# A change to a kernel

A Trainium2 kernel in Tile. Each change is traced through the code before it is run; then its result is given, and at the end why.

## The inputs

From the reference program:

~~~python
kernel_name = 'mk_gnn_preln_d1_gnn_r8_bad59f'
def setup_inputs(seed: int=0):
    np.random.seed(seed)
    _w = jnp.asarray
    def _rec_inputs():
        import jax
        import jax.numpy as jnp
        _gk = jax.random.key(seed)
        x = -0.0003713 + 1 * jax.random.normal(jax.random.fold_in(_gk, 1), (12500, 256), jnp.float32)
        src = jax.random.randint(jax.random.fold_in(_gk, 2), (200000,), 0, 12500, jnp.int32)
        dst = jnp.minimum((12500 * jax.random.uniform(jax.random.fold_in(_gk, 3), (200000,)) ** 2.0).astype(jnp.int32), 99999)
        _o = jnp.argsort(dst, stable=True)
        src = src[_o]
        dst = dst[_o]
        return (x, src, dst)
    x, src, dst = _rec_inputs()
    def _L0_gnn_setup():
        import jax, jax.numpy as jnp
        import numpy as np
        N, HID, HEADS = (6250, 256, 8)
        D = HID // HEADS
        E = 100000
        def _gnn_layer(x, edge_index, Wq, bq, Wk, bk, Wv, bv, Wskip, bskip, gamma, beta):
            n = x.shape[0]
            src, dst = (edge_index[0], edge_index[1])
            q = (x @ Wq + bq).reshape(n, HEADS, D)
            k = (x @ Wk + bk).reshape(n, HEADS, D)
            v = (x @ Wv + bv).reshape(n, HEADS, D)
            logits = jnp.einsum('ehd,ehd->eh', q[dst], k[src]) / jnp.sqrt(jnp.float32(D))
            seg_max = jax.ops.segment_max(logits, dst, num_segments=n)
            expv = jnp.exp(logits - seg_max[dst])
            denom = jax.ops.segment_sum(expv, dst, num_segments=n)
            attn = expv / denom[dst]
            agg = jax.ops.segment_sum(attn[:, :, None] * v[src], dst, num_segments=n)
            out = agg.reshape(n, HID) + (x @ Wskip + bskip)
            h = jax.nn.gelu(out, approximate=False)
            y = x + h
            mu = jnp.mean(y, axis=-1, keepdims=True)
            var = jnp.var(y, axis=-1, keepdims=True)
            return (y - mu) / jnp.sqrt(var + 1e-05) * gamma + beta
        key = jax.random.key(seed)
        ks = jax.random.split(key, 12)
        s = 0.02
        x = jax.random.normal(ks[0], (N, HID), dtype=jnp.float32)
        edge_index = jax.random.randint(ks[1], (2, E), 0, N, dtype=jnp.int64)
        Wq = jax.random.normal(ks[2], (HID, HID), dtype=jnp.float32) * s
        bq = jnp.zeros((HID,), dtype=jnp.float32)
        Wk = jax.random.normal(ks[3], (HID, HID), dtype=jnp.float32) * s
        bk = jnp.zeros((HID,), dtype=jnp.float32)
        Wv = jax.random.normal(ks[4], (HID, HID), dtype=jnp.float32) * s
        bv = jnp.zeros((HID,), dtype=jnp.float32)
        Wskip = jax.random.normal(ks[5], (HID, HID), dtype=jnp.float32) * s
        bskip = jnp.zeros((HID,), dtype=jnp.float32)
        gamma = jnp.ones((HID,), dtype=jnp.float32)
        beta = jnp.zeros((HID,), dtype=jnp.float32)
        return {'x': x, 'edge_index': edge_index, 'Wq': Wq, 'bq': bq, 'Wk': Wk, 'bk': bk, 'Wv': Wv, 'bv': bv, 'Wskip': Wskip, 'bskip': bskip, 'gamma': gamma, 'beta': beta}
    _L0_gnn_all = _L0_gnn_setup()
    _L0_gnn_in = {k: v for k, v in _L0_gnn_all.items() if k in ('Wq', 'bq', 'Wk', 'bk', 'Wv', 'bv', 'Wskip', 'bskip', 'gamma', 'beta')}
    del _L0_gnn_all
    return {'x': x, 'src': src, 'dst': dst, 'L0_gnn_Wq': _L0_gnn_in['Wq'], 'L0_gnn_bq': _L0_gnn_in['bq'], 'L0_gnn_Wk': _L0_gnn_in['Wk'], 'L0_gnn_bk': _L0_gnn_in['bk'], 'L0_gnn_Wv': _L0_gnn_in['Wv'], 'L0_gnn_bv': _L0_gnn_in['bv'], 'L0_gnn_Wskip': _L0_gnn_in['Wskip'], 'L0_gnn_bskip': _L0_gnn_in['bskip'], 'L0_gnn_gamma': _L0_gnn_in['gamma'], 'L0_gnn_beta': _L0_gnn_in['beta']}
~~~

## The kernel

This version passes the check below. Parts that the changes do not touch are left out, as marked.

~~~python
import math
from contextlib import ExitStack
import concourse.bass as bass
import concourse.tile as tile
from concourse import mybir
from concourse._compat import with_exitstack
from concourse.bass import ds
from concourse.masks import make_identity
F32 = mybir.dt.float32
BF16 = mybir.dt.bfloat16
I32 = mybir.dt.int32
AF = mybir.ActivationFunctionType
OP = mybir.AluOpType
# ... lines 14 to 17 left out
P = 128
HEADS = 8
# ... lines 20 to 22 left out
S = 8
K = 3
CH = K * P
# ... lines 26 to 39 left out
def gnn_kernel(ctx: ExitStack, tc: tile.TileContext, x, src, dst, Wq, bq, Wk, bk, Wv, bv,
               Wskip, bskip, gamma, beta, out):
    nc = tc.nc
    N, HID = x.shape
    E = src.shape[0]
    D = HID // HEADS
    KC = HID // P
    SUMS = HEADS * (D + 1)
# ... lines 48 to 75 left out
    def pieces(b3, b, scale, places=range(2)):
        with tc.tile_pool(name="pcs", bufs=1) as pool:
# ... lines 78 to 83 left out
            nc.vector.tensor_scalar(left[:, 0, :], left[:, 0, :], scale, None, op0=OP.mult)
# ... lines 85 to 90 left out
            nc.vector.tensor_scalar(left[:, 0, :], t[:, 0, :], own[:, 1:2], None, op0=OP.mult)
            for i in (1, 2):
                nc.vector.tensor_scalar(own[:, 1:2], own[:, 0:1], float(i), None,
                                        op0=OP.is_equal)
                nc.vector.scalar_tensor_tensor(left[:, 0, :], t[:, i, :], own[:, 1:2],
                                               left[:, 0, :], op0=OP.mult, op1=OP.add)
# ... lines 97 to 114 left out
    def project(between):
# ... lines 116 to 123 left out
        with tc.tile_pool(name="proj_c", bufs=1) as cpool, \
                tc.tile_pool(name="proj", bufs=2) as pool, \
                tc.tile_pool(name="proj_ps", bufs=2, space=PSUM) as psum:
# ... lines 127 to 146 left out
            def prepare(g):
# ... lines 148 to 166 left out
                last = nc.vector.scalar_tensor_tensor(nr[:, :, 0], mv[:, :, 0], -1.0, nr[:, :, 1],
                                                      op0=OP.mult, op1=OP.mult)
# ... lines 169 to 174 left out
            for g, (b0, n) in enumerate(zip(starts, sizes)):
# ... lines 176 to 179 left out
                if g == 3:
# ... lines 181 to 184 left out
                    nc.vector.tensor_scalar(w_q, w_q, qscale, None, op0=OP.mult)
# ... lines 186 to 211 left out
    def queries(q_tab):
        with tc.tile_pool(name="qry", bufs=2) as pool, \
                tc.tile_pool(name="qry_ps", bufs=2, space=PSUM) as psum:
            for b in range(NBLK):
                h = pool.tile([P, HID], F32, name="h_q")
                nc.sync.dma_start(h, h_tab[b * P:(b + 1) * P, :])
                hT, _ = transposed(pool, psum, h)
# ... lines 219 to 226 left out
    def finish(pool, psum, n, xt, sums, weights, h, b_s, bet, o):
# ... lines 228 to 233 left out
        for b in range(n):
            hT, _ = transposed(pool, psum, h[:, b, :])
# ... lines 236 to 245 left out
        nc.vector.scalar_tensor_tensor(nm, mean, -1.0, rstd, op0=OP.mult, op1=OP.mult)
# ... lines 247 to 253 left out
    NST = -(-(LEN + LEN // 128) // (CH - 1))
    KL = next(n for n in range(1, K + 1)
# ... lines 256 to 263 left out
    idx = pl.tile([P, S, K, NST], I32, name="idx")
# ... lines 265 to 271 left out
    with tc.tile_pool(name="pln", bufs=1) as pool, tc.tile_pool(name="pln_e", bufs=1) as ep, \
            tc.tile_pool(name="pln_ps", bufs=1, space=PSUM) as psum:
# ... lines 274 to 281 left out
    with tc.If(fits > 0) as branch:
        table = dram.tile([S, NT, SUMS], F32, name="table")
# ... lines 284 to 286 left out
    with branch.Else():
        gtab = dram.tile([NP + P, SUMS + HEADS], F32, name="gtab")
# ... lines 289 to 291 left out
        with tc.tile_pool(name="gfin", bufs=2) as pool, \
                tc.tile_pool(name="gfin_c", bufs=1) as cpool, \
                tc.tile_pool(name="gfin_ps", bufs=2, space=PSUM) as psum:
# ... lines 295 to 298 left out
            for b0 in range(0, NBLK, NB):
                xt = pool.tile([P, NB, HID], F32, name="x_f")
                sums = pool.tile([P, NB, SUMS], F32, name="sums")
# ... lines 302 to 311 left out
                for t, tab, w in ((sums, gtab, SUMS), (h, h_tab, HID)):
# ... lines 313 to 344 left out
def early_rows(tc, pool, psum, src, n, NST, ident, late):
# ... lines 346 to 348 left out
    nc.sync.dma_start(rows_i, bass.AP(tensor=src.tensor,
                                      offset=src.offset + EARLY * STEP + (K - 1) * P - 1,
# ... lines 351 to 353 left out
    ps = psum.tile([P, K, NST], F32, name="ps_i")
# ... lines 355 to 358 left out
def gather_early(nc, pool, x, at, x_early):
    n, _, HID = x_early.shape
# ... lines 361 to 371 left out
def make_plan(tc, pool, ep, psum, src, dst, N, LEN, NST, SLACK, NT, dram, ident, flag, idx, d0_row,
# ... lines 373 to 441 left out
    for s in range(S):
        ps = psum.tile([P, K, NST], F32, name="ps_i")
        for j in range(K):
# ... lines 445 to 492 left out
    nc.vector.tensor_scalar(lead, lead, -1.0, float(P - 1), op0=OP.mult, op1=OP.add)
# ... lines 494 to 498 left out
    nc.vector.tensor_scalar(full, done, float(P), None, op0=OP.is_ge)
# ... lines 500 to 510 left out
    nc.vector.tensor_tensor_scan(gvu[:, 0], one, more_b, 0.0, op0=OP.mult, op1=OP.add)
    nc.vector.tensor_sub(done, done, gvu[:, 0])
    nc.vector.tensor_sub(lead, nn[:, :S], lead)
    nc.vector.scalar_tensor_tensor(gvu[:, 1].rearrange("o (t s) -> o t s", s=S), done3, float(P),
                                   lead[:, None, :].to_broadcast([1, NST, S]), op0=OP.mult,
# ... lines 516 to 534 left out
    for i in (1, 2):
        nc.vector.scalar_tensor_tensor(tmp, num, k[:, 2:3], wide[:, i], op0=OP.is_equal,
                                       op1=OP.mult)
# ... lines 538 to 544 left out
    nc.vector.scalar_tensor_tensor(k[:, 3:4], k[:, 0:1], float(P), k[:, 3:4], op0=OP.mult,
# ... lines 546 to 548 left out
    nc.vector.scalar_tensor_tensor(k[:, 6:7], k[:, 6:7], float(NT), k[:, 5:6], op0=OP.mult,
# ... lines 550 to 559 left out
    nc.vector.tensor_scalar(due, due, FIN_RATE, None, op0=OP.mult)
# ... lines 561 to 583 left out
    nc.vector.tensor_scalar(real, real, -PAD, PAD, op0=OP.mult, op1=OP.add)
# ... lines 585 to 590 left out
    nc.vector.tensor_scalar(pen[:, :, 1:CH], pen[:, :, 1:CH], BIG, -BIG, op0=OP.mult,
# ... lines 592 to 627 left out
    nc.vector.tensor_scalar(flag[:, 0:1], w2[:, 5:6], -1.0, 1.0, op0=OP.mult, op1=OP.add)
def make_near(tc, near, near_n, late):
    nc = tc.nc
    wide = S * WN
    with tc.tile_pool(name="near", bufs=1) as pool:
# ... lines 633 to 645 left out
        for out, cols in ((near, wide), (near_n, near_n.shape[1])):
# ... lines 647 to 671 left out
            nc.vector.tensor_scalar(n, n, -2.0, None, op0=OP.mult)
            acc = n
            nc.vector.tensor_scalar(acc, n, pick[:, 2:3], pick[:, 0:1], op0=OP.mult, op1=OP.add)
            nc.vector.tensor_scalar(acc, acc, pick[:, 1:2], None, op0=OP.add)
            for r, t in ((3, sq), (4, low)):
                nc.vector.scalar_tensor_tensor(acc, t, pick[:, r:r + 1], acc, op0=OP.mult,
# ... lines 678 to 680 left out
            if cols < wide:
                ends = pool.tile([6 * S, 1], F32, name="near_e")
                nc.vector.tensor_sub(ends, pick[:, 3:4], pick[:, 5:6])
                for a, w in ((0, WNN), (P, WN)):
                    first = slice(a, a + 4 * w, w)
                    nc.vector.tensor_scalar(out[:, first], grp[:, first], ends, None,
                                            op0=OP.mult)
def walk_streams(tc, N, HID, NST, KL, many, ident, idx, d0_row, slot_row, near, near_n, e_tab, pen_tab, h_tab,
# ... lines 689 to 692 left out
    SUMS = HID + HEADS
    D = HID // HEADS
# ... lines 695 to 701 left out
        before = latest.get(ins.ins.engine)
# ... lines 703 to 711 left out
    class Pair:
# ... lines 713 to 715 left out
        def places(self):
            self.sums = self.pool.tile([P, 2, SUMS], F32, name="sums")
# ... lines 718 to 745 left out
            self.keep(nc.vector.tensor_mul(
                self.o.rearrange("p b (h d) -> p b h d", h=HEADS),
                self.sums[:, :, HEADS:].rearrange("p b (h d) -> p b h d", h=HEADS),
                self.den[:, :, :, None].to_broadcast([P, 2, HEADS, D])))
        def skip(self):
            self.ps = self.ps_o()
            self.keep(nc.tensor.matmul(self.ps, one_row, b_s3, start=True, stop=False,
                                       skip_group_check=True))
            for b in range(2):
                for c in range(KC):
                    self.keep(nc.tensor.matmul(self.ps[:, b, :], self.hT[:, b, c, :], w_s[:, c, :],
                                               start=False, stop=False, skip_group_check=True))
        def add(self):
            for b in range(2):
                self.keep(nc.tensor.matmul(self.ps[:, b, :], ident, self.o[:, b, :], start=False,
                                           stop=True, skip_group_check=True))
        def gelu(self):
            self.keep(nc.scalar.activation(self.g, self.ps, AF.Gelu))
        def stats(self):
            self.keep(nc.vector.tensor_add(self.g, self.g, self.h))
            st = self.pool.tile([P, 2, 6], F32, name="st")
            self.mv = self.pool.tile([P, 2, 2], F32, name="mv" + self.own, bufs=self.depth)
            for b in range(2):
                self.keep(nc.vector.bn_stats(st[:, b, :], self.g[:, b, :]))
            for b in range(2):
                self.keep(nc.vector.bn_aggr(self.mv[:, b, :], st[:, b, :]))
        def root(self):
            self.rstd = self.pool.tile([P, 2], F32, name="rstd" + self.own, bufs=self.depth)
            self.keep(nc.scalar.activation(self.rstd, self.mv[:, :, 1], AF.Sqrt, bias=eps))
        def factors(self):
            self.nm = self.pool.tile([P, 2], F32, name="nm" + self.own, bufs=self.depth)
            self.keep(nc.vector.reciprocal(self.rstd, self.rstd))
            self.keep(nc.vector.scalar_tensor_tensor(self.nm, self.mv[:, :, 0], -1.0, self.rstd,
                                                     op0=OP.mult, op1=OP.mult))
        def normal(self):
            for b in range(2):
                self.keep(nc.scalar.activation(self.g[:, b, :], self.g[:, b, :], AF.Identity,
                                               scale=self.rstd[:, b:b + 1],
                                               bias=self.nm[:, b:b + 1]))
        def shifted(self):
            self.xb = hot_ps.tile([P, 2, HID], F32, name="ps_hot")
            self.keep(nc.tensor.matmul(self.xb, one_row, b_o3, start=True, stop=False,
                                       skip_group_check=True))
            for b in range(2):
                self.keep(nc.tensor.matmul(self.xb[:, b, :], ident, self.x[:, b, :], start=False,
                                           stop=True, skip_group_check=True))
        def scale(self):
            self.keep(nc.vector.tensor_mul(self.g, self.g,
                                           gam[:, None, :].to_broadcast([P, 2, HID])))
            self.keep(nc.vector.tensor_add(self.y, self.g, self.xb))
        def store(self, b):
            if b == 0 and not self.own:
                self.nodes = loaded(slot_row[0:1, self.m, 0:2], N - P)
            self.keep(nc.sync.dma_start(out[ds(self.nodes[b], P), :], self.y[:, b, :]))
    class Last(Pair):
        own, depth = "_l", 4
        def __init__(self, pool, m, room, ps_h, ps_o, keep):
            Pair.__init__(self, pool, m, ps_h, ps_o, keep)
            self.room = room
        def places(self):
            room = self.room
            self.sums = room[:, :2 * SUMS].rearrange("p (b d) -> p b d", b=2)
            self.x = room[:, 2 * SUMS:2 * SUMS + 2 * HID].rearrange("p (b d) -> p b d", b=2)
            self.h = room[:, 2 * SUMS + 2 * HID:2 * SUMS + 4 * HID].rearrange(
                "p (b d) -> p b d", b=2)
            self.o = self.g = self.sums[:, :, HEADS:]
            self.y = self.x
        def fetch_rows(self):
            self.places()
            self.nodes = loaded(slot_row[0:1, self.m, 0:2], N - P)
            for b, node in enumerate(self.nodes):
                self.keep(nc.sync.dma_start(self.x[:, b, :], x[ds(node, P), :]))
                self.keep(nc.sync.dma_start(self.h[:, b, :], h_tab[ds(node, P), :]))
        def find_sums(self):
            self.rows = loaded(slot_row[0:1, self.m, 2:4], S * NT - P)
        def fetch_sums(self):
            for b, row in enumerate(self.rows):
                self.keep(nc.sync.dma_start(self.sums[:, b, :], tab[ds(row, P), :]))
    rest = []
    with ExitStack() as es:
# ... lines 826 to 832 stand in the diff
        work = pool_of("work", 2)
        fin = pool_of("fin", 2)
        qe_ps = pool_of("qe_ps", 2, space=PSUM)
        hot_ps = pool_of("hot_ps", 2, space=PSUM)
        xt_ps = pool_of("xt_ps", 1, space=PSUM)
        ag_ps = pool_of("ag_ps", 1, space=PSUM)
        ones = one.tile([P, 1], F32, name="ones")
        nc.vector.memset(ones, 1.0)
        low0 = one.tile([SH, 1], F32, name="low0")
        nc.vector.memset(low0, -BIG)
        wden = []
        for i in range(2):
            t = one.tile([P, S, HEADS], F32, name=f"wden{i}")
            nc.vector.memset(t, 1.0)
            wden.append(t)
        def nodes(c):
            return loaded(d0_row[0:1, c * S:(c + 1) * S], N - 1)
        dummy = one.tile([1, 2], F32, name="dummy")
        nc.vector.memset(dummy, 1.0)
        def table_of(function):
            keep(nc.scalar.activation(dummy[:, 1:2], dummy[:, 0:1], function))
        def tiles_of(c):
            return KL if c == NST - 1 else K
        step = [dict() for _ in range(NST + 3)]
        def where(s):
            return (0, NARROW[s], WNN) if s in NARROW else (s // 2 - 1, s % 2 * WN, WN)
        def prefetch(c):
            g = step[c]
            g["et"] = early.tile([6 * S, CH], BF16, name="et")
            keep(nc.sync.dma_start(g["et"], e_tab[c]))
        def penalties(c):
            g = step[c]
            g["pen"] = early.tile([P, CH + 1], F32, name="pen", bufs=2)
            keep(nc.sync.dma_start(g["pen"], bass.AP(
                tensor=pen_tab.tensor, offset=pen_tab.offset + c * 2 * S * (CH + 1),
                ap=[[CH + 1, 2 * S], [0, HEADS], [1, CH + 1]])))
        def windows(c):
            hw = step[c]["hw"] = hold.tile([P, 3, HID], F32, name="hw")
            for s, node in enumerate(nodes(c)):
                i, at, w = where(s)
                keep(nc.sync.dma_start(hw[at:at + w, i, :], h_tab[ds(node, w), :]))
        def turn_windows(c, part):
            g = step[c]
            tiles = (range(1), range(1, 3))[part]
            ps = hot_ps.tile([P, 2, KC, P], F32, name="ps_hot")[:, :len(tiles)]
            for b, i in enumerate(tiles):
                for k in range(KC):
                    keep(nc.tensor.transpose(ps[:, b, k, :], g["hw"][:, i, k * P:(k + 1) * P],
                                             ident))
            g["hwT"] = hold.tile([P, 2, KC, P], F32, name="hwT", bufs=1)[:, :len(tiles)]
            keep(nc.scalar.copy(g["hwT"], ps))
        def queries(c, part):
            g = step[c]
            if part == 0:
                g["qw"] = hold.tile([P, 3, HID], F32, name="qw")
            tiles = (slice(0, 1), slice(1, 3))[part]
            n = tiles.stop - tiles.start
            ps = hot_ps.tile([P, 2, HID], F32, name="ps_hot")[:, :n]
            keep(nc.tensor.matmul(ps, one_row, b_q3[:, :n], start=True, stop=False,
                                  skip_group_check=True))
            for b in range(n):
                for k in range(KC):
                    keep(nc.tensor.matmul(ps[:, b, :], g["hwT"][:, b, k, :], w_q[:, k, :],
                                          start=False, stop=k == KC - 1, skip_group_check=True))
            keep(nc.scalar.copy(g["qw"][:, tiles, :], ps))
        def gather(c, j):
            t = gath.tile([P, S, KV], F32, name="kv")
            for s in range(1 if is_early(c) and j == K - 1 else 0, S):
                nc.gpsimd.indirect_dma_start(
# ... lines 902 to 912 stand in the diff
            if is_early(c):
                step[c]["xe"] = hold.tile([P, HID], F32, name="xe")
                keep(nc.sync.dma_start(step[c]["xe"], x_early[c - EARLY]))
        def early_stats(c):
            g = step[c]
            st = hold.tile([P, 6], F32, name="st_e")
            g["mv"] = hold.tile([P, 2], F32, name="mv_e")
            g["rs"] = hold.tile([P, 2], F32, name="rs_e")
            keep(nc.vector.bn_stats(st, g["xe"]))
            keep(nc.vector.bn_aggr(g["mv"], st))
        def early_root(c):
            g = step[c]
            keep(nc.scalar.activation(g["rs"][:, 0:1], g["mv"][:, 1:2], AF.Sqrt, bias=eps))
        def early_normal(c):
            g = step[c]
            keep(nc.vector.reciprocal(g["rs"][:, 0:1], g["rs"][:, 0:1]))
            keep(nc.vector.scalar_tensor_tensor(g["rs"][:, 1:2], g["mv"][:, 0:1], -1.0,
                                                g["rs"][:, 0:1], op0=OP.mult, op1=OP.mult))
            keep(nc.scalar.activation(g["xe"], g["xe"], AF.Relu, scale=g["rs"][:, 0:1],
                                      bias=g["rs"][:, 1:2]))
        def early_turn(c):
            g = step[c]
            ps = hot_ps.tile([P, 2, KC, P], F32, name="ps_hot")[:, 0]
            for k in range(KC):
                keep(nc.tensor.transpose(ps[:, k, :], g["xe"][:, k * P:(k + 1) * P], ident))
            g["xT"] = hold.tile([P, KC, P], F32, name="xT_e", bufs=1)
            keep(nc.scalar.copy(g["xT"], ps))
        def early_project(c):
            g = step[c]
            ps = hot_ps.tile([P, 2 * HID], F32, name="ps_hot")
            keep(nc.tensor.matmul(ps, one_row, b_kv3.rearrange("o b d -> o (b d)"), start=True,
                                  stop=False, skip_group_check=True))
            for k in range(KC):
                keep(nc.tensor.matmul(ps, g["xT"][:, k, :], w_kv[:, k, :], start=False,
                                      stop=k == KC - 1, skip_group_check=True))
            keep(nc.scalar.copy(g["kv"][K - 1][:, 0, :], ps))
        def hot_e(c, i):
            if i == 0:
                step[c]["to_e"] = hot.tile([P, S // 2, CH], F32, name="to_e")
            ps = hot_ps.tile([P, S * WN], F32, name="ps_hot")
            keep(nc.tensor.matmul(ps[:, :CH], near[:, i * P:(i + 1) * P], step[c]["et"],
                                  start=True, stop=True))
            keep(nc.scalar.activation(step[c]["to_e"][:, i, :], ps[:, :CH], AF.Relu, scale=-1.0,
                                      bias=ones))
        def hot_n(c, j):
            n = near_n.shape[1]
            if j == 0:
                step[c]["to_n"] = hot.tile([P, K, n], F32, name="to_n", bufs=1)
            ps = hot_ps.tile([P, S * WN], F32, name="ps_hot")[:, :n]
            keep(nc.tensor.matmul(ps, step[c]["et"][:, j * P:(j + 1) * P], near_n, start=True,
                                  stop=True))
            keep(nc.scalar.activation(step[c]["to_n"][:, j, :], ps, AF.Relu, scale=-1.0,
                                      bias=ones))
        def spread(c, j, half):
            g = step[c]
            ps = qe_ps.tile([P, 2, 2, HID], F32, name="ps_qe")
            for a in range(2):
                for b in range(2):
                    r = slice(b * WN, (b + 1) * WN)
                    keep(nc.tensor.matmul(ps[:, b, a, :],
                                          g["to_e"][r, 2 * half + a, j * P:(j + 1) * P],
                                          g["qw"][r, (half + a) * half, :], start=True, stop=True))
            g["qe", half] = ps
        def times(c, j, half):
            g = step[c]
            k = g["kv"][j][:, 4 * half:4 * half + 4, :HID].rearrange("p (a b) d -> p a b d", a=2)
            keep(nc.vector.tensor_tensor(k, g["qe", half].rearrange("p b a d -> p a b d"), k,
                                         op=OP.mult))
        def total(c, j):
            g = step[c]
            if j == 0:
                g["L"] = work.tile([P, K, SH], F32, name="L")
            keep(nc.vector.tensor_reduce(g["L"][:, j, :].rearrange("p (s h) -> p s h", s=S),
                                         g["kv"][j][:, :, :HID].rearrange(
                                             "p s (h d) -> p s h d", h=HEADS),
                                         AX.X, OP.add))
        def turn(c, j):
            g = step[c]
            if j == 0:
                g["xt"] = xt_ps.tile([P, 512], F32, name="ps_x")
            keep(nc.tensor.transpose(g["xt"][:SH, j * P:(j + 1) * P], g["L"][:, j, :], ident))
            if j == 0:
                keep(nc.scalar.copy(g["xt"][:SH, 0:1],
                                    low0 if c == 0 else step[c - 1]["M"][:, CH - 1:]))
        def maxima(c):
            g = step[c]
            n = tiles_of(c) * P
            X, R, pen = g["xt"][:SH, :n], g["xt"][SH:, :n], g["pen"]
            M = g["M"] = work.tile([SH, CH], F32, name="M")[:, :n]
            W = g["W"] = work.tile([SH, CH], F32, name="W", bufs=1)[:, :n]
            keep(nc.vector.tensor_tensor_scan(R, pen[:SH, :n], X, -BIG, op0=OP.add, op1=OP.max))
            keep(nc.vector.tensor_tensor_scan(mirrored(M, 0, n), mirrored(pen[SH:, :], 1, n),
                                              mirrored(R, 0, n), -BIG, op0=OP.add, op1=OP.max))
            keep(nc.vector.tensor_tensor(W, X, M, op=OP.subtract))
            keep(nc.scalar.activation(W, W, AF.Exp))
        def turn_back(c):
            g = step[c]
            g["w"] = g["xt"][:, :K * SH].rearrange("p (k n) -> p k n", k=K)
            for j in range(tiles_of(c)):
                keep(nc.tensor.transpose(g["w"][:, j, :], g["W"][:, j * P:(j + 1) * P],
# ... lines 1013 to 1019 stand in the diff
                                    g["w"][:, j, :].rearrange("p (s h) -> p s h", s=S)))
        def weigh(c, j):
            g = step[c]
            t = g["vw"][j]
            wj = g["w"][:, j, :].rearrange("p (s h) -> p s h", s=S)
            keep(nc.vector.tensor_tensor(
                t[:, :, HEADS:].rearrange("p s (h d) -> p s h d", h=HEADS),
                wj[:, :, :, None].to_broadcast([P, S, HEADS, D]),
                t[:, :, HEADS:].rearrange("p s (h d) -> p s h d", h=HEADS), op=OP.mult))
            if j == 0:
                keep(nc.vector.tensor_tensor(t[:, :, :HEADS], wj, wden[c % 2], op=OP.mult))
        def add_up(c, i, tiles=range(K)):
            g = step[c]
            streams = [s for s in range(S) if where(s)[0] == i]
            if tiles[0] == 0:
                g["ps", i] = (hot_ps.tile([P, 2 * HID], F32, name="ps_hot")
                              if i == 1 or i == 2 and c > NST - 3 else
                              ag_ps.tile([P, 2 * HID], F32, name="ps_a"))[:, :SUMS]
            ps = g["ps", i]
            for j in tiles:
                for s in streams:
                    _, at, w = where(s)
                    keep(nc.tensor.matmul(ps[at:at + w, :],
                                          g["to_n"][:, j, i * P + at:i * P + at + w],
                                          g["vw"][j][:, s, :], start=j == 0,
                                          stop=j == tiles_of(c) - 1, skip_group_check=True))
            if tiles[-1] < tiles_of(c) - 1:
                return
            if i == 0:
                g["sums"] = work.tile([P, 3, SUMS], F32, name="sums_w", bufs=1)
                g["nodes"] = nodes(c)
            keep(nc.scalar.copy(g["sums"][:, i, :], ps))
            if c + 1 < NST:
                for s in streams:
                    at = where(s)[1]
                    keep(nc.scalar.copy(step[c + 1]["kv"][0][0:1, s, HID - HEADS:],
                                        ps[at:at + 1, :]))
            for s in streams:
                _, at, w = where(s)
                keep(nc.sync.dma_start(table[s, ds(g["nodes"][s], USED[w]), :],
                                       g["sums"][at + 1:at + 1 + USED[w], i, :]))
        due = {}
        for m in range(NPAIR):
            due.setdefault(min(NST, FIN_FIRST + m * FIN_RATE // 32), []).append(m)
        assert all(len(ms) == 1 for c, ms in due.items() if c < NST)
        rest = due.get(NST - 1, []) + due.get(NST, [])
        extra = [m for m in rest if m >= SURE]
        rest = [m for m in rest if m < SURE]
        prefetch(0)
        penalties(0)
        windows(0)
        prefetch(1)
        penalties(1)
        for c in range(2):
            for j in range(tiles_of(c)):
                gather(c, j)
            if c == 0:
                windows(1)
                prefetch(2)
        early_fetch(2)
        for i in range(S // 2):
            hot_e(0, i)
        for c in range(2):
            for part in range(2):
                turn_windows(c, part)
                queries(c, part)
            if c == 0:
                windows(2)
                for half in range(2):
                    spread(0, 0, half)
        for i in range(S // 2):
            hot_e(1, i)
        for j in range(K - 1):
            for half in range(2):
                times(0, j, half)
                spread(0, j + 1, half)
            total(0, j)
            if j == 0:
                nc.vector.memset(step[0]["kv"][0][0:1, :, HID - HEADS:], 0.0)
            turn(0, j)
        assert len(rest) <= 4
        lasts, banks = [], {}
        def room(i):
            if i % 2 == 0:
                room.tile = gath.tile([P, S, KV], F32, name="kv").rearrange("p s d -> p (s d)")
            half = S * KV // 2
            return room.tile[:, i % 2 * half:i % 2 * half + half]
        def bank(i):
            def get():
                if i % 2 == 0:
                    banks[i // 2] = qe_ps.tile([P, 2, 2, HID], F32, name="ps_qe")
                return banks[i // 2][:, i % 2]
            return get
        def last(i):
            if i < len(rest):
                lasts.append(Last(fin, rest[i], room(i),
                                  lambda: hot_ps.tile([P, 2, KC, P], F32, name="ps_hot"),
                                  bank(i), keep))
                lasts[i].fetch_rows()
        pair = before = None
        for c in range(NST - 1):
            pair_next = None
            if c in due:
                pair_next = Pair(fin, due[c][0],
                                 lambda: hot_ps.tile([P, 2, KC, P], F32, name="ps_hot"),
# ... lines 1125 to 1131 stand in the diff
                early_normal(c + 1)
            if before:
                before.factors()
                before.normal()
            for half in range(2):
                times(c, K - 1, half)
                spread(c + 1, 0, half)
                hot_n(c, half)
            total(c, K - 1)
            hot_n(c, 2)
            if before:
                before.shifted()
            turn(c, K - 1)
            if before:
                before.scale()
                before.store(0)
            if pair:
                pair.turn()
                pair.divisors()
                pair.skip()
            if is_early(c + 1):
                early_turn(c + 1)
            if c + 2 < NST:
                turn_windows(c + 2, 0)
            maxima(c)
            turn_back(c)
            weights(c)
            for half in range(2):
                times(c + 1, 0, half)
                spread(c + 1, 1, half)
            total(c + 1, 0)
            if pair:
# ... lines 1164 to 1169 stand in the diff
                before.store(1)
            if c == NST - 2:
                for i in range(4):
                    last(i)
            if pair:
                pair.add()
            if c + 2 < NST:
                queries(c + 2, 0)
            if pair:
                pair.gelu()
            if is_early(c + 1):
                early_project(c + 1)
            if c + 2 < NST:
                turn_windows(c + 2, 1)
                hot_e(c + 2, 0)
                queries(c + 2, 1)
# ... lines 1186 to 1191 stand in the diff
                table_of(AF.Sqrt)
            add_up(c, 0, range(K - 1, K))
            if c + 2 < NST:
                penalties(c + 2)
            if c + 3 < NST:
                prefetch(c + 3)
            early_fetch(c + 3)
# ... lines 1199 to 1205 stand in the diff
            if is_early(c + 2):
                early_stats(c + 2)
            if pair:
                pair.stats()
            if is_early(c + 2):
                early_root(c + 2)
            if pair:
                pair.root()
            if pair or is_early(c + 2):
                table_of(AF.Exp)
            for half in range(2):
                times(c + 1, 1, half)
                if tiles_of(c + 1) == K:
                    spread(c + 1, K - 1, half)
            total(c + 1, 1)
            if tiles_of(c + 1) < K:
                turn(c + 1, 1)
            if tiles_of(c + 1) == K:
                turn(c + 1, 1)
            before, pair = pair, pair_next
            if c > 1:
                step[c - 2] = None
        c = NST - 1
        for j in range(tiles_of(c)):
            if tiles_of(c) == K and j < 2:
                times(c, K - 1, j)
            hot_n(c, j)
            if tiles_of(c) == K and j == 1:
                total(c, K - 1)
        if tiles_of(c) == K:
            turn(c, K - 1)
        maxima(c)
        if pair:
            table_of(AF.Gelu)
            pair.divisors()
            pair.divide()
        if before:
            before.factors()
        turn_back(c)
        weights(c)
        weigh(c, 0)
        if pair:
            pair.add()
            pair.gelu()
        if before:
            before.normal()
            before.shifted()
        for p in lasts[:1]:
            p.turn()
        for j in range(1, tiles_of(c) - 1):
            weigh(c, j)
        for i in range(3):
            add_up(c, i, range(tiles_of(c) - 1))
        weigh(c, tiles_of(c) - 1)
        for p in lasts:
            p.find_sums()
        for i in range(3):
            add_up(c, i, range(tiles_of(c) - 1, tiles_of(c)))
        for p in lasts[:1]:
            p.skip()
        if before:
            before.scale()
        for p in lasts:
            p.fetch_sums()
        if pair:
            pair.stats()
            pair.root()
            pair.factors()
            pair.normal()
            pair.shifted()
            pair.scale()
            table_of(AF.Gelu)
        for p in lasts[1:]:
            p.turn()
            p.skip()
        for p in (before, pair):
            if p:
                p.store(0)
                p.store(1)
        for p in lasts:
# ... lines 1286 to 1313 left out
def walk_partitions(tc, src, dst, N, NP, HID, ident, flag, q_tab, kv_tab, table, dram):
# ... lines 1315 to 1317 left out
    D = HID // HEADS
    SUMS = HID + HEADS
    ROW = SUMS + HEADS
# ... lines 1321 to 1331 left out
    with tc.tile_pool(name="zero", bufs=1) as pool:
# ... lines 1333 to 1339 left out
        nc.vector.memset(first0[:, :SUMS], 0.0)
        nc.vector.memset(first0[:, SUMS:], -BIG)
# ... lines 1342 to 1348 left out
    with tc.tile_pool(name="prep", bufs=1) as pool:
# ... lines 1350 to 1361 left out
        nc.vector.scalar_tensor_tensor(d, first, own, d, op0=OP.mult, op1=OP.add)
        nc.vector.scalar_tensor_tensor(slot[:, :C - 1], same[:, 1:], float(OFF), d[:, :C - 1],
                                       op0=OP.mult, op1=OP.add)
# ... lines 1365 to 1369 left out
    gath = walk.enter_context(tc.tile_pool(name="gath", bufs=3))
# ... lines 1371 to 1373 left out
    def gather(c):
        qt = gath.tile([P, T, HID], F32, name="qt")
        kvt = gath.tile([P, T, KV], F32, name="kvt")
        for j in range(T):
            t = c * T + j
            for o, tab, idx in ((qt, q_tab, dst_i), (kvt, kv_tab, src_i)):
                nc.gpsimd.indirect_dma_start(
                    out=o[:, j, :], out_offset=None, in_=tab[:, :],
                    in_offset=bass.IndirectOffsetOnAxis(ap=idx[:, t:t + 1], axis=0))
        loaded[c] = (qt, kvt)
    for c in range(min(2, NCHUNK)):
        gather(c)
    prev_m = prev_a = None
    scatters = []
    for c in range(NCHUNK):
        if c + 2 < NCHUNK:
            gather(c + 2)
# ... lines 1391 to 1415 left out
        if c:
            nc.vector.tensor_mul(heads(A[:, 0, :SUMS]), heads(prev_a[:, T, :SUMS]),
                                 W[:, :, 0:1].to_broadcast([P, HEADS, D + 1]))
        else:
            nc.vector.memset(A[:, 0, :SUMS], 0.0)
        a4 = A[:, 1:, :SUMS].rearrange("p t (h d) -> p t h d", h=HEADS)
# ... lines 1422 to 1426 left out
        nc.scalar.copy(A[:, 1:, SUMS:], M[:, :, 1:].rearrange("p h t -> p t h"))
        for j in range(T):
            t = c * T + j
            nc.vector.scalar_tensor_tensor(A[:, j + 1, :SUMS], A[:, j, :SUMS], same[:, t:t + 1],
                                           A[:, j + 1, :SUMS], op0=OP.mult, op1=OP.add)
# ... lines 1432 to 1440 left out
    with tc.tile_pool(name="mrg", bufs=1) as pool, \
            tc.tile_pool(name="mrg_ps", bufs=1, space=PSUM) as psum:
# ... lines 1443 to 1459 left out
        nc.vector.tensor_scalar(pen, eq, BIG, -BIG, op0=OP.mult, op1=OP.add)
        best = pool.tile([P, 2, 2, HEADS], F32, name="best")
        wide = pool.tile([P, HEADS, P], F32, name="wide")
        for j in range(2):
            mT = psum.tile([P, HEADS, P], F32, name="ps_m")
            for h in range(HEADS):
                nc.tensor.transpose(mT[:, h, :],
                                    part[j][:, SUMS + h:SUMS + h + 1].to_broadcast([P, P]), ident)
# ... lines 1468 to 1472 left out
        scaled = pool.tile([P, 2, SUMS], F32, name="scaled")
        for i in range(2):
            nc.vector.tensor_max(fac[:, i], best[:, i, 0], best[:, i, 1])
            nc.vector.tensor_sub(fac[:, i], part[i][:, SUMS:], fac[:, i])
        nc.scalar.activation(fac, fac, AF.Exp)
        for i in range(2):
            nc.vector.tensor_mul(heads(scaled[:, i]), heads(part[i][:, :SUMS]),
# ... lines 1480 to 1487 left out
        before = pool.tile([P, 2, P], F32, name="before")
# ... lines 1489 to 1493 left out
        nc.vector.scalar_tensor_tensor(where, prior, float(OFF), label, op0=OP.mult, op1=OP.add)
        where_i = pool.tile([P, 2], I32, name="where_i")
        nc.vector.tensor_copy(where_i, where)
        for i in range(2):
            ps = psum.tile([P, SUMS], F32, name=f"ps_sum{i}")
# ... lines 1499 to 1501 left out
            nc.vector.tensor_copy(row[:, :SUMS], ps)
            nc.vector.memset(row[:, SUMS:], 0.0)
# ... lines 1504 to 1508 left out
def sort_edges(tc, src_i, dst_i, sorted_d, ident, nblk):
    nc = tc.nc
    C = dst_i.shape[1]
    with tc.tile_pool(name="srt", bufs=1) as one, tc.tile_pool(name="srt2", bufs=2) as two, \
            tc.tile_pool(name="srt_ps", bufs=1, space=PSUM) as psum:
# ... lines 1514 to 1547 left out
        with tc.For_i(0, C, 1) as i:
            _, _, ps = one_hot(i)
# ... lines 1550 to 1557 left out
        nc.vector.tensor_tensor_scan(cum, ones[:, :nblk], tot, 0.0, op0=OP.mult, op1=OP.add)
        nc.vector.tensor_sub(cum, cum, tot)
        nc.vector.tensor_add(base, cum, ps_a)
        with tc.For_i(0, C, 1) as i:
# ... lines 1562 to 1575 left out
            nc.vector.scalar_tensor_tensor(scr[:, 1], ps_t[:, 1, :], dcol, below,
                                           op0=OP.is_equal, op1=OP.mult)
# ... lines 1578 to 1612 left out
~~~

## The check

Each version is built for the chip and then run in the instruction-level simulator with its race detector on. The run must end, and the outputs must be finite and agree with the reference within bounds. A version can fail by a data race, a semaphore race, a deadlock, NaN or inf, wrong values, a read of memory that it has not written, or a refusal by the build. The simulator fills memory that was never written with NaN and refuses most reads of bytes that still belong to an earlier tile. Tile gives a tile its slot at its first write; tiles of one tag take their slots in the order in which the code first writes them, while other ready work may be reordered; a deadlock over slots is found when the kernel is built.

## Change 1, to the kernel above

~~~diff
--- before.py
+++ after.py
@@ -826,7 +826,7 @@
         def pool_of(name, bufs, **kw):
             return es.enter_context(tc.tile_pool(name=name, bufs=bufs, **kw))
         one = pool_of("wk1", 1)
-        gath = pool_of("gath", 7)
+        gath = pool_of("gath", 6)
         early = pool_of("early", 3)
         hold = pool_of("hold", 2)
         hot = pool_of("hot", 2)
@@ -902,11 +902,9 @@
                     out=t[:, s, :], out_offset=None, in_=kv_tab[:, :],
                     in_offset=bass.IndirectOffsetOnAxis(ap=idx[:, s, j, c:c + 1], axis=0))
             step[c].setdefault("kv", []).append(t)
-        def gather_some(c, tiles):
-            if c < NST:
-                for j in tiles:
-                    if j < tiles_of(c):
-                        gather(c, j)
+        def gather_next(c, j):
+            if c + 2 < NST and j < tiles_of(c + 2):
+                gather(c + 2, j)
         def is_early(c):
             return EARLY <= c < NST - 1
         def early_fetch(c):
@@ -1013,7 +1011,8 @@
                                          ident[:SH, :SH]))
         def weights(c):
             g = step[c]
-            g["vw"] = [t[:, :, HID - HEADS:] for t in g["kv"]]
+            g["vw"] = [work.tile([P, S, SUMS], F32, name="vw", bufs=K - 1) for _ in range(K - 1)]
+            g["vw"] += [t[:, :, HID - HEADS:] for t in g["kv"][K - 1:]]
             keep(nc.scalar.copy(wden[c % 2][0:1], g["kv"][0][0:1, :, HID - HEADS:HID]))
             for j in range(1, tiles_of(c)):
                 keep(nc.scalar.copy(g["vw"][j][:, :, :HEADS],
@@ -1125,7 +1124,6 @@
                                  lambda: ag_ps.tile([P, 2 * HID], F32, name="ps_a").rearrange(
                                      "p (b d) -> p b d", b=2),
                                  keep)
-            gather_some(c + 2, range(1))
             if c + 3 < NST:
                 windows(c + 3)
             if is_early(c + 1):
@@ -1164,6 +1162,7 @@
                 table_of(AF.Gelu)
                 pair.divide()
             weigh(c, 0)
+            gather_next(c, 0)
             if pair_next:
                 pair_next.fetch()
             if before:
@@ -1186,6 +1185,7 @@
                 for i in range(1, S // 2):
                     hot_e(c + 2, i)
             weigh(c, 1)
+            gather_next(c, 1)
             add_up(c, 0, range(K - 1))
             weigh(c, 2)
             if pair or is_early(c + 2):
@@ -1199,7 +1199,7 @@
             add_up(c, 1)
             turn(c + 1, 0)
             add_up(c, 2)
-            gather_some(c + 2, range(1, K))
+            gather_next(c, 2)
             if c == NST - 2 and pair_next:
                 pair_next.turn()
                 pair_next.skip()
~~~

### Trace

**1. The hunks, in order.**
- Hunk 1: pool `gath` goes from 7 to 6 slots; it holds tag `kv`, shape `[P, S, KV]` F32, used by `gather` and `room`.
- Hunk 2: `gather_some(c, tiles)` is replaced by `gather_next(c, j)`, which gathers tile `j` of step `c + 2`.
- Hunk 3: `weights` now takes `g["vw"][0]` and `g["vw"][1]` from a new SBUF tag `vw` in `work`, shape `[P, S, SUMS]` F32, `bufs=K - 1` = 2. Only `g["kv"][K - 1:]` stays a view of `kv`.
- Hunk 4: the gather of tile 0 of step `c + 2` leaves the top of the trip.
- Hunks 5 and 6: `gather_next(c, 0)` follows `weigh(c, 0)`, and `gather_next(c, 1)` follows `weigh(c, 1)`.
- Hunk 7: the end of the trip gathers only tile 2 of step `c + 2`.

**2. Shapes.** `HID` = 256, `HEADS` = 8, `D` = 32, `SUMS` = 264, `S` = 8, `K` = 3. The line defining `KV` is left out. It follows from the old view: `t[:, :, HID - HEADS:]` feeds a matmul into `ps[..., :SUMS]`, so `KV` − 248 = 264 and `KV` = 512.

In the old view, columns 0..7 are `kv` columns 248..255, the spent tail of the keys, and columns 8..263 are `kv` columns 256..511, the gathered values.

**3. Space.** One `kv` slot is 8 × 512 × 4 = 16,384 bytes per partition, and one is released. Two `vw` slots are 2 × 8 × 264 × 4 = 16,896 bytes. The net growth is 512 bytes plus any padding. The full total cannot be formed, because several pools and constants are left out, so no refusal is claimed on space.

**4. Gather coverage.** Trip `c` gathers `(c + 2, 0)`, `(c + 2, 1)`, `(c + 2, 2)` in that order. The guards `c + 2 < NST` and `j < tiles_of(c + 2)` are the old guards with `c + 2` put in.

`setdefault("kv", []).append(t)` therefore keeps list index equal to `j`. `add_up(c + 1, i)` writes `step[c + 2]["kv"][0]` one trip later, when the tile exists. `early_project(c + 1)` writes `kv[K - 1]` of step `c + 1`, gathered at the end of trip `c − 1`. The indices hold.

**5. Who writes `vw[0]` and `vw[1]` before the first read?** `weights(0)` creates both tiles. Its writes are:
- `copy(wden[c % 2][0:1], g["kv"][0][0:1, :, HID - HEADS:HID])`, which writes `wden` and no byte of `vw`.
- For `j` = 1, 2: `copy(g["vw"][j][:, :, :HEADS], g["w"][:, j, :]...)`, which fills columns 0..7 only.

`weigh` is outside the diff and still reads `t = g["vw"][j]`. Its first instruction has `t[:, :, HEADS:]` as both output and second input. For `j` = 0 on trip 0, `t` is the fresh tile: columns 8..263 of all 8 streams on all 128 partitions are read, and no printed line has written them under the name `vw`. The gathers write `kv` only. Lines 1164 to 1169 and 1013 to 1019 stand in the diff, so no unseen line lies between creation and this read in `weights` or `weigh`.

The suspicion is confirmed: `weigh(0, 0)` multiplies the weights by 128 × 8 × 256 unwritten elements. `weigh(0, 1)` does the same, since the scalar copy filled only columns 0..7 of `vw[1]`.

**6. Later trips.** From trip 1 the two new `vw` tiles take the slots of trip 0's tiles, so the same read meets bytes of an earlier tile. The gathered values in `kv[0]` and `kv[1]` are never read again. The carried row that `add_up` copies into `step[c + 1]["kv"][0][0:1, s, HID - HEADS:]` is read only in its first 8 columns, by the `wden` copy. The numerators carried between steps are lost.

**7. Do 6 `kv` slots deadlock?** The prologue writes 6 tiles, steps 0 and 1, and fills the pool.
- `kv(c, 0)`: last readers are `total(c, 0)` in trip `c − 1` and the `wden` copy in `weights(c)`. Its last writers are the carry copies of `add_up(c − 1, i)`. All stand before `gather_next(c, 0)`.
- `kv(c, 1)`: last reader is `total(c, 1)` at the end of trip `c − 1`, before `gather_next(c, 1)`.
- `kv(c, 2)`: last reader is `add_up(c, 2)`, the line before `gather_next(c, 2)`.

On trip 0, gather `(2, 0)` takes the slot of `kv(0, 0)`, gather `(2, 1)` that of `kv(0, 1)`, and gather `(2, 2)` that of `kv(0, 2)`. A middle trip repeats this shifted by `c`. None of those last accesses needs a tile of step `c + 2`, so each release can come without the waiting gather.

**8. The last loop trip, `c = NST − 2`.** No gather runs. `last(0..3)` asks for up to two `room` tiles of tag `kv`, after `weigh(c, 0)`. By step 7, `kv(NST − 2, 0)` and `kv(NST − 2, 1)` are both finished after `weights(c)`. Live tiles are `kv(NST − 2, 2)` and at most three of step `NST − 1`, which makes 4, and two rooms make 6. The count fits.

**9. The `vw` slots.** `vw[0]` and `vw[1]` of trip `c` are last read by `add_up(c, 2)`. In trip `c + 1` the first write of `vw[1]` is the scalar copy in `weights`, and that of `vw[0]` comes in `weigh`. Both stand after `add_up(c, 2)`, whose scalar copies are earlier in the code. Two slots serve two tiles per trip without a cycle.

In the tail with `KL` < 3, `g["kv"][K - 1:]` is empty and `vw` has 2 entries, enough for `KL` of 1 or 2. The value of `KL` rests on lines left out.

**10. Operand legality.** In `weigh`, `wj` is the one PSUM input and `t` is SBUF, starting at partition 0, offset 8 F32 elements. The Trainium skill, page "PSUM — Partial Sum Buffer", allows a Vector instruction at most one tensor input from PSUM, and this one has one. `g["vw"][j][:, s, :]` is an SBUF moving operand with 264 columns, within one bank of 512. PSUM tiles, banks and `start` flags are untouched.

**11. Ordering.** The removed `gather_some` calls held no manual waits; every dependency on `kv` and `vw` is tracked per tile, and each slot's reuse follows its release. The changed lines add no unordered pair.

**12. Weighing.** Slots, indices and operands close, and the 512 bytes of growth leave only an unquantified chance of a refusal for space. The fault of step 5 is certain on every schedule once the `fits > 0` branch runs `walk_streams`; the call lies in lines left out. The first bad access is the first instruction of `weigh(0, 0)`, reading `vw[0][:, :, HEADS:]`, a tile with no earlier write. NaN or wrong sums in `add_up` would come only after it. The forecast is a failure on a read of unwritten or earlier-tile memory.

Verdict before the run: it reads memory that it has not written, or goes out of bounds (chance of passing: 2 in 100).

### Result

The version read memory that it had not written, or went out of bounds.

~~~text
RuntimeError: Attempt to read data for sbuf tensor vw_2785 (id: 401) accessed memory that's potentially conflicting with
  - kvo_1597 (line 197, id: 268)
  - kvo_1718 (line 197, id: 290)
~~~

## Trying a fix

Step 5 found this fault: `vw_2785` is a fresh tile of tag `vw` whose value columns `weigh` reads unwritten. The bytes read still belong to `kvo_1597` and `kvo_1718`, tiles likely made in left-out lines. The second input must come from the gathered tile, `g["kv"][j][:, :, HID:]`.

~~~diff
--- before.py
+++ after.py
@@ -1025,5 +1025,5 @@
                 t[:, :, HEADS:].rearrange("p s (h d) -> p s h d", h=HEADS),
                 wj[:, :, :, None].to_broadcast([P, S, HEADS, D]),
-                t[:, :, HEADS:].rearrange("p s (h d) -> p s h d", h=HEADS), op=OP.mult))
+                g["kv"][j][:, :, HID:].rearrange("p s (h d) -> p s h d", h=HEADS), op=OP.mult))
             if j == 0:
                 keep(nc.vector.tensor_tensor(t[:, :, :HEADS], wj, wden[c % 2], op=OP.mult))
~~~

`weigh` now reads gathered values, carried row included, and fills columns 8 to 263 of `vw`; for tile 2 both names mean the same bytes. Each `gather_next` still follows its `weigh`. In trip `NST - 2` the second room may wait for `weigh(c, 1)`, which needs no room, so six slots should close. A left-out dependency or a hidden semaphore race remains the smaller risk. Chance of passing: 86 in 100.

The patched version passed the check.

The pass bears out the cause, the space and the six slots; no hunk was tested alone, and the patched version was not run on a chip. The patch cures the fault: the gathered values and the carried row reach the sums again. It gives up no part of the change, but tiles 0 and 1 of `kv` stay in use until `weigh(c, 0)` and `weigh(c, 1)`. `weigh` serves loop and tail alike, so no other place needs mending.

## Why change 1 failed

A newly allocated tile holds nothing of the tile that its name used to view; for most reads, the bytes have to be written under the new tile first. The rule comes from the check, which refuses most reads of bytes that still belong to an earlier tile.

Before the change the same line of `weigh` was safe, because `t` was the view `t[:, :, HID - HEADS:]` of a tile that `gather` had filled.

The code settles that a chip would be harmed too (not run): the weights would multiply leftover SBUF contents for two of three tiles.

The trace in hindsight. Steps 5 and 6 decided it, and both hold. The message names the tile and not the instruction; that the owners are not `vw` tiles points to trip 0, as step 5 has it.

Step 2 inferred `KV` = 512 from the old view, since the line that defines it is left out; the patched version's `[:, :, HID:]` against 8 × 32 columns agrees. Step 7's slot pairing on trip 0 was a guess: in the failing version `kv(0, 1)` is finished after `total(0, 1)`, before `kv(0, 0)`. Step 12 rested on the unseen call of `walk_streams`.

The failing run settled the doubts about space, slots and the call, though not which slot each tile takes: the version built, so the 512 bytes fit and no slot deadlock arose, and `walk_streams` ran.

The last readers in steps 7 and 8 hold for the failing version. In the patched version `weigh(c, 0)` and `weigh(c, 1)` read `kv` too, so on the last loop trip the second room may wait for `weigh(c, 1)`. Step 6's lost numerators are back, read in row 0 of `g["kv"][0][:, :, HID:]`.

To carry over. When a name that was a view of a filled tile becomes a newly allocated tile, check every instruction that reads through that name, whether or not it also writes it: unless the bytes have been written under the new tile by then, point the input back at the tile that holds the data, or copy the data into the new tile first.
